# A change to a kernel

A Trainium2 kernel in raw Bass. Each change is traced through the code before it is run; then its result is given, and at the end why.

## The inputs

The reference program's inputs, by name, type and shape:

~~~text
L0_attn_hidden_states: float32 [2, 1024, 512]
L0_attn_Wq: float32 [512, 512]
L0_attn_Wk: float32 [128, 512]
L0_attn_Wv: float32 [128, 512]
L0_attn_Wo: float32 [512, 512]
L0_ffn_base_w: float32 [512, 512]
L0_ffn_base_b: float32 [512]
L0_ffn_A: float32 [64, 512]
L0_ffn_B: float32 [16, 512, 64]
L0_ffn_router_w: float32 [16, 512]
~~~

## The kernel

This version passes the check below.

~~~python
from contextlib import ExitStack
import numpy as np
import concourse.bass as bass
from concourse import mybir
ALU = mybir.AluOpType
ACT = mybir.ActivationFunctionType
AX_X = mybir.AxisListType.X
F32 = mybir.dt.float32
BF16 = mybir.dt.bfloat16
P = 128
BANK = 512
BATCH, SEQ, HID = 2, 1024, 512
HEADS, KV_HEADS, HEAD_DIM = 32, 8, 16
HALF = HEAD_DIM // 2
GROUP = HEADS // KV_HEADS
RANK, EXPERTS = 64, 16
TOKENS = BATCH * SEQ
TILES = TOKENS // P
KC = HID // P
CHUNK = BANK
CHUNKS = TOKENS // CHUNK
CT = CHUNK // P
QT = SEQ // P
STEPS = BATCH * KV_HEADS
ZC = EXPERTS * RANK // P
MASKED = -1.0e38
SCALE = HEAD_DIM ** -0.5
LN_EPS = 1e-5
TOP_EPS = 1e-6
LORA_SCALING = 32.0 / 64.0
QUERY_PARTS = (0, 0, 0, 1, 1, 2)
KEY_PARTS = (0, 1, 2, 0, 1, 0)
TERMS = len(QUERY_PARTS) * HEAD_DIM
SHIFT_PARTS = 2
ROWS = TERMS + SHIFT_PARTS
POSITIONS = [(c, j, max(0, P * j - BANK * c)) for c in range(SEQ // BANK) for j in range((c + 1) * BANK // P)]
NPOS = len(POSITIONS)
LAST_OF_HALF = [max(v for v, p in enumerate(POSITIONS) if p[0] == c) for c in range(2)]
FIRST_OF_HALF = [min(v for v, p in enumerate(POSITIONS) if p[0] == c) for c in range(2)]
MAX_UNITS = [(i, h, k0, min(BANK, P * (i + 1) - k0), k0 + BANK >= P * (i + 1))
             for i in range(QT) for h in range(GROUP) for k0 in range(0, P * (i + 1), BANK)]
NMAX = len(MAX_UNITS)
MAX_AT = range(2, 10)
MAX_PER = NMAX // len(MAX_AT)
P_SLOTS = 3
S_CREDIT = 2
START = 1
P_CREDIT = 3
def project(nc, T, DR):
    with ExitStack() as ctx:
        def sb(name, shape, dt=F32):
            return ctx.enter_context(nc.sbuf_tensor(name, shape, dt))
        def sem(name):
            return ctx.enter_context(nc.semaphore(name))
        ps = ctx.enter_context(nc.psum_tensor("prj_ps", [P, 8, BANK], F32))
        x = sb("x", [P, 2, CT, HID])
        xnT = sb("xnT", [P, 2, KC, CHUNK])
        wq = sb("wq", [P, KC, HID])
        wk = sb("wk", [P, KC, KV_HEADS * HEAD_DIM])
        wvr = sb("wvr", [P, KC, KV_HEADS * HEAD_DIM + EXPERTS])
        wa = sb("wa", [P, KC, P])
        cos = sb("cos", [P, SEQ])
        sin = sb("sin", [P, SEQ])
        stats = sb("stats", [P, CT, 6])
        mv = sb("mv", [P, CT, 2])
        std = sb("std", [P, CT])
        rstd = sb("rstd", [P, CT])
        prod = sb("prod", [P, 4, CHUNK])
        rot = sb("rot", [P, 2, 2, CHUNK])
        parts = sb("parts", [P, 2, 3, 2, CHUNK], BF16)
        spare = T["oT"][:, :, :].rearrange("p t n -> p (t n)")
        def take(*shape):
            nonlocal spare
            n = int(np.prod(shape))
            names = "abcd"[:len(shape)]
            v = spare[:, 0:n]
            spare = spare[:, n:]
            if len(shape) > 1:
                v = v.rearrange(f"p ({' '.join(names)}) -> p {' '.join(names)}", **dict(zip(names, shape)))
            return v
        rest = take(2, 2, CHUNK)
        logit = take(TILES, EXPERTS)
        rt = take(10, TILES, EXPERTS)
        rs = take(8, TILES)
        place = take(TILES, EXPERTS)
        combT = take(2, P)
        x_in = [sem(f"x_in{i}") for i in range(2)]
        w_in = sem("w_in")
        w2_in = sem("w2_in")
        rope_in = sem("rope_in")
        masks_made = sem("masks_made")
        ln_step = sem("ln_step")
        var_ready = sem("var_ready")
        std_ready = sem("std_ready")
        xn_ready = sem("xn_ready")
        tr_done = sem("tr_done")
        xt_ready = sem("xt_ready")
        xd_out = [sem(f"xd_out{i}") for i in range(2)]
        qk_proj = sem("qk_proj")
        rope_read = sem("rope_read")
        rope_add = sem("rope_add")
        hi_ready = sem("hi_ready")
        rest_ready = sem("rest_ready")
        mid_ready = sem("mid_ready")
        low_ready = sem("low_ready")
        parts_out = [sem(f"parts_out{i}") for i in range(2)]
        va_proj = sem("va_proj")
        va_read = sem("va_read")
        rt_step = sem("rt_step")
        shifted = sem("shifted")
        expd = sem("expd")
        comb_ready = sem("comb_ready")
        comb_tr = sem("comb_tr")
        comb_copied = sem("comb_copied")
        comb_out = sem("comb_out")
        NR = 3
        block = ctx.enter_context(nc.Block())
        def rot_rows(r):
            return P if r % NR < 2 else KV_HEADS * HALF
        @block.sync
        def _(sp):
            def load_x(ck):
                if ck >= 2:
                    sp.wait_ge(tr_done, ck - 1)
                sp.dma_start(x[:, ck % 2], DR["x"][CHUNK * ck:CHUNK * (ck + 1), :].rearrange(
                    "(t p) n -> p t n", p=P)).then_inc(x_in[ck % 2], 16)
            load_x(0)
            for dst, src in ((wq, "wq"), (wk, "wk"), (wvr, "wvr"), (wa, "wa")):
                sp.dma_start(dst[:, :, :], DR[src].rearrange("(c p) n -> p c n", p=P)).then_inc(w_in, 16)
            load_x(1)
            sp.dma_start(cos[:, :], DR["cos"]).then_inc(rope_in, 16)
            sp.dma_start(sin[:, :], DR["sin"]).then_inc(rope_in, 16)
            for dst, src in ((T["base"], "base"), (T["wB"], "wB"), (T["wo"], "wo")):
                sp.dma_start(dst[:, :, :], DR[src].rearrange("(c p) n -> p c n", p=P)).then_inc(w2_in, 16)
            sp.dma_start(T["bias"][:, :], DR["bias"].to_broadcast([P, HID])).then_inc(w2_in, 16)
            for ck in range(CHUNKS):
                b, off = divmod(ck * CHUNK, SEQ)
                sp.wait_ge(xt_ready, KC * (ck + 1))
                for t in range(CT):
                    sp.dma_start(DR["xn_tiles"][CT * ck + t],
                                 xnT[:, ck % 2, :, P * t:P * (t + 1)]).then_inc(xd_out[ck % 2], 16)
                if ck + 2 < CHUNKS:
                    load_x(ck + 2)
                for k in range(NR):
                    r = NR * ck + k
                    rows = rot_rows(r)
                    for part, ready in enumerate((hi_ready, mid_ready, low_ready)):
                        sp.wait_ge(ready, r + 1)
                        for o in range(2):
                            if k < 2:
                                dst = DR["q_parts"][part, b, 16 * k:16 * k + 16, HALF * o:HALF * (o + 1),
                                                    off:off + CHUNK]
                            else:
                                dst = DR["k_parts"][b, :, part, HALF * o:HALF * (o + 1), off:off + CHUNK]
                            sp.dma_start(dst, parts[0:rows, r % 2, part, o, :]).then_inc(parts_out[r % 2], 16)
            for half in range(2):
                sp.wait_ge(comb_copied, half + 1)
                sp.dma_start(DR["combine"][half * P:(half + 1) * P, :], combT[:, half, :]).then_inc(comb_out, 16)
            sp.wait_ge(comb_out, 32)
            sp.wait_ge(w2_in, 64)
            n0, n1 = (NR * CHUNKS + 1) // 2, NR * CHUNKS // 2
            sp.wait_ge(parts_out[0], 96 * n0)
            sp.wait_ge(parts_out[1], 96 * n1)
            for i in range(2):
                sp.wait_ge(xd_out[i], 16 * CT * CHUNKS // 2)
        @block.gpsimd
        def _(pool):
            ident, identb, seen, late = T["ident"], T["identb"], T["max_mask"], T["exp_mask"]
            pool.memset(ident[:, :], 0.0).then_inc(masks_made, 1)
            pool.memset(seen[:, :], 0.0).then_inc(masks_made, 1)
            pool.memset(late[:, :], 0.0).then_inc(masks_made, 1)
            pool.memset(rt[:, 9], 0.0).then_inc(masks_made, 1)
            pool.wait_ge(masks_made, 4)
            pool.affine_select(out=ident[:, :], in_=ident[:, :], compare_op=ALU.not_equal, fill=1.0, base=0,
                               pattern=[[-1, P]], channel_multiplier=1).then_inc(masks_made, 1)
            pool.affine_select(out=seen[:, BANK - P:BANK], in_=seen[:, BANK - P:BANK], compare_op=ALU.is_ge,
                               fill=MASKED, base=0, pattern=[[-1, P]], channel_multiplier=1).then_inc(masks_made, 1)
            pool.affine_select(out=late[:, :], in_=late[:, :], compare_op=ALU.is_ge, fill=MASKED, base=0,
                               pattern=[[1, P]], channel_multiplier=-1).then_inc(masks_made, 1)
            pool.iota(place[:, :, :], pattern=[[0, TILES], [-1, EXPERTS]], base=EXPERTS, channel_multiplier=0,
                      allow_small_or_imprecise_dtypes=True).then_inc(masks_made, 1)
            pool.wait_ge(masks_made, 5)
            pool.tensor_copy(identb[:, :], ident[:, :]).then_inc(masks_made, 1)
            for r in range(NR * CHUNKS):
                rows, s = rot_rows(r), r % 2
                pool.wait_ge(hi_ready, r + 1)
                if r >= 2:
                    pool.wait_ge(low_ready, r - 1)
                pool.tensor_tensor(rest[0:rows, s], rot[0:rows, s], parts[0:rows, s, 0],
                                   ALU.subtract).then_inc(rest_ready, 1)
                pool.wait_ge(mid_ready, r + 1)
                pool.wait_ge(rest_ready, r + 1)
                pool.tensor_tensor(parts[0:rows, s, 2], rest[0:rows, s], parts[0:rows, s, 1],
                                   ALU.subtract).then_inc(low_ready, 1)
        @block.tensor
        def _(pe):
            def product(out, lhsT, rhs):
                for c in range(KC):
                    ins = pe.matmul(out, lhsT(c), rhs(c), start=(c == 0), stop=(c == KC - 1))
                return ins
            pe.wait_ge(masks_made, 9)
            for ck in range(CHUNKS):
                s = ck % 2
                if ck:
                    pe.wait_ge(va_read, 3 * ck)
                    pe.wait_ge(rope_read, NR * ck)
                for t in range(CT):
                    pe.wait_ge(xn_ready, CT * ck + t + 1)
                    for c in range(KC):
                        ins = pe.transpose(ps[:, c, P * t:P * (t + 1)], x[:, s, t, P * c:P * (c + 1)],
                                           T["ident"][:, :])
                ins.then_inc(tr_done, 1)
                if ck == 0:
                    pe.wait_ge(w_in, 64)
                pe.wait_ge(xt_ready, KC * (ck + 1))
                for k in range(2):
                    if ck:
                        pe.wait_ge(rope_read, NR * (ck - 1) + k + 1)
                    for o in range(2):
                        ins = product(ps[:, 4 + 2 * k + o, :],
                                      lambda c: wq[:, c, P * (2 * k + o):P * (2 * k + o + 1)],
                                      lambda c: xnT[:, s, c, :])
                    ins.then_inc(qk_proj, 1)
                product(ps[:, 0, :], lambda c: wk[:, c, :], lambda c: xnT[:, s, c, :]).then_inc(qk_proj, 1)
                product(ps[:, 1, :], lambda c: wa[:, c, :], lambda c: xnT[:, s, c, :]).then_inc(va_proj, 1)
                W = KV_HEADS * HEAD_DIM + EXPERTS
                for t in range(CT):
                    ins = product(ps[:, 2 + t // 2, W * (t % 2):W * (t % 2 + 1)],
                                  lambda c: xnT[:, s, c, P * t:P * (t + 1)], lambda c: wvr[:, c, :])
                    if t % 2:
                        ins.then_inc(va_proj, 1)
            pe.wait_ge(comb_ready, 1)
            pe.wait_ge(va_read, 3 * CHUNKS)
            for half in range(2):
                ins = pe.transpose(ps[:, half, 0:P],
                                   rt[:, 8, 8 * half:8 * half + 8, :].rearrange("p t e -> p (t e)"), T["ident"][:, :])
            ins.then_inc(comb_tr, 1)
        @block.scalar
        def _(act):
            def root(ck):
                act.wait_ge(var_ready, ck + 1)
                if ck:
                    act.wait_ge(xn_ready, CT * ck)
                act.activation(std[:, :], mv[:, :, 1], ACT.Sqrt).then_inc(std_ready, 1)
            root(0)
            for ck in range(CHUNKS):
                s = ck % 2
                b, off = divmod(ck * CHUNK, SEQ)
                act.wait_ge(tr_done, ck + 1)
                if ck >= 2:
                    act.wait_ge(xd_out[s], 16 * CT * (ck // 2))
                for c in range(2):
                    act.copy(xnT[:, s, c, :], ps[:, c, :]).then_inc(xt_ready, 1)
                if ck + 1 < CHUNKS:
                    root(ck + 1)
                for k in range(NR):
                    r = NR * ck + k
                    rows, q = rot_rows(r), r % 2
                    act.wait_ge(rope_add, 2 * (r + 1))
                    if r >= 2:
                        act.wait_ge(parts_out[q], 96 * (r // 2))
                    act.copy(parts[0:rows, q, 0], rot[0:rows, q]).then_inc(hi_ready, 1)
                    act.wait_ge(rest_ready, r + 1)
                    act.copy(parts[0:rows, q, 1], rest[0:rows, q]).then_inc(mid_ready, 1)
                act.wait_ge(va_proj, 3 * ck + 1)
                act.copy(T["hT"][:, CHUNK * ck:CHUNK * (ck + 1)], ps[:, 1, :]).then_inc(va_read, 1)
                W, V = KV_HEADS * HEAD_DIM + EXPERTS, KV_HEADS * HEAD_DIM
                for d in range(2):
                    act.wait_ge(va_proj, 3 * ck + 2 + d)
                    pair = ps[:, 2 + d, 0:2 * W].rearrange("p (t n) -> p t n", t=2)
                    tile = off // P + 2 * d
                    for t in range(2):
                        ins = act.copy(T["v"][:, b, :, tile + t, :],
                                       pair[:, t, 0:V].rearrange("p (g d) -> p g d", g=KV_HEADS))
                    ins = act.copy(logit[:, CT * ck + 2 * d:CT * ck + 2 * d + 2, :], pair[:, :, V:W])
                    ins.then_inc(va_read, 1)
            act.wait_ge(shifted, 1)
            act.activation(rt[:, 1], rt[:, 0], ACT.Exp).then_inc(expd, 1)
            act.wait_ge(comb_tr, 1)
            for half in range(2):
                act.copy(combT[:, half, :], ps[:, half, 0:P]).then_inc(comb_copied, 1)
        @block.vector
        def _(dve):
            ln = [0]
            def norm_chunk(ck):
                s = ck % 2
                dve.wait_ge(x_in[s], 16 * (ck // 2 + 1))
                if ck:
                    dve.wait_ge(xn_ready, CT * ck)
                for t in range(CT):
                    dve.bn_stats(stats[:, t, :], x[:, s, t, :]).then_inc(ln_step, 1)
                ln[0] += CT
                dve.wait_ge(ln_step, ln[0])
                for t in range(CT):
                    dve.bn_aggr(mv[:, t, :], stats[:, t, :]).then_inc(ln_step, 1)
                ln[0] += CT
                dve.wait_ge(ln_step, ln[0])
                dve.tensor_scalar(mv[:, :, 1], mv[:, :, 1], LN_EPS, None, ALU.add).then_inc(var_ready, 1)
                dve.wait_ge(std_ready, ck + 1)
                dve.reciprocal(rstd[:, :], std[:, :]).then_inc(ln_step, 1)
                ln[0] += 1
                dve.wait_ge(ln_step, ln[0])
                for t in range(CT):
                    dve.tensor_scalar(x[:, s, t, :], x[:, s, t, :], mv[:, t, 0:1], rstd[:, t:t + 1],
                                      ALU.subtract, ALU.mult).then_inc(xn_ready, 1)
            norm_chunk(0)
            for ck in range(CHUNKS):
                s = ck % 2
                off = ck * CHUNK % SEQ
                dve.wait_ge(tr_done, ck + 1)
                if ck >= 2:
                    dve.wait_ge(xd_out[s], 16 * CT * (ck // 2))
                for c in range(2, KC):
                    dve.tensor_copy(xnT[:, s, c, :], ps[:, c, :]).then_inc(xt_ready, 1)
                if ck + 1 < CHUNKS:
                    norm_chunk(ck + 1)
                if ck == 0:
                    dve.wait_ge(rope_in, 32)
                for k in range(NR):
                    r = NR * ck + k
                    rows, q = rot_rows(r), r % 2
                    dve.wait_ge(qk_proj, r + 1)
                    if r:
                        dve.wait_ge(rope_add, 2 * r)
                    if k < 2:
                        first, second, lo = ps[:, 4 + 2 * k, :], ps[:, 5 + 2 * k, :], 0
                    else:
                        first, second, lo = ps[0:rows, 0, :], ps[rows:2 * rows, 0, :], rows
                    ct, st = cos[0:rows, off:off + CHUNK], sin[0:rows, off:off + CHUNK]
                    ct2, st2 = cos[lo:lo + rows, off:off + CHUNK], sin[lo:lo + rows, off:off + CHUNK]
                    dve.tensor_tensor(prod[0:rows, 0], first, ct, ALU.mult)
                    dve.tensor_tensor(prod[0:rows, 1], second, st2, ALU.mult)
                    dve.tensor_tensor(prod[0:rows, 2], second, ct2, ALU.mult)
                    dve.tensor_tensor(prod[0:rows, 3], first, st, ALU.mult).then_inc(rope_read, 1)
                    dve.wait_ge(rope_read, r + 1)
                    if r >= 2:
                        dve.wait_ge(rest_ready, r - 1)
                        dve.wait_ge(hi_ready, r - 1)
                    dve.tensor_tensor(rot[0:rows, q, 0], prod[0:rows, 0], prod[0:rows, 1],
                                      ALU.subtract).then_inc(rope_add, 1)
                    dve.tensor_tensor(rot[0:rows, q, 1], prod[0:rows, 2], prod[0:rows, 3],
                                      ALU.add).then_inc(rope_add, 1)
            steps = [0]
            def link(ins):
                steps[0] += 1
                ins.then_inc(rt_step, 1)
                dve.wait_ge(rt_step, steps[0])
            def wide(a):
                return a.unsqueeze(2).to_broadcast([P, TILES, EXPERTS])
            dve.wait_ge(va_read, 3 * CHUNKS)
            link(dve.tensor_reduce(rs[:, 0], logit[:, :, :], AX_X, ALU.max))
            dve.tensor_tensor(rt[:, 0], logit[:, :, :], wide(rs[:, 0]), ALU.subtract).then_inc(shifted, 1)
            dve.wait_ge(expd, 1)
            link(dve.tensor_reduce(rs[:, 1], rt[:, 1], AX_X, ALU.add))
            link(dve.reciprocal(rs[:, 2], rs[:, 1]))
            link(dve.tensor_tensor(rt[:, 2], rt[:, 1], wide(rs[:, 2]), ALU.mult))
            dve.wait_ge(masks_made, 9)
            for best, weights in ((0, 2), (1, 4)):
                link(dve.tensor_reduce(rs[:, 3 + best], rt[:, weights], AX_X, ALU.max))
                link(dve.tensor_tensor(rt[:, 5], rt[:, weights], wide(rs[:, 3 + best]), ALU.is_equal))
                link(dve.tensor_tensor(rt[:, 5], rt[:, 5], place[:, :, :], ALU.mult))
                link(dve.tensor_reduce(rs[:, 5], rt[:, 5], AX_X, ALU.max))
                link(dve.tensor_tensor(rt[:, 6 + best], rt[:, 5], wide(rs[:, 5]), ALU.is_equal))
                if best == 0:
                    link(dve.scalar_tensor_tensor(out=rt[:, 4], in0=rt[:, 6], scalar=-2.0, in1=rt[:, 2],
                                                  op0=ALU.mult, op1=ALU.add))
            link(dve.scalar_tensor_tensor(out=rs[:, 6], in0=rs[:, 3], scalar=TOP_EPS, in1=rs[:, 4],
                                          op0=ALU.add, op1=ALU.add))
            link(dve.reciprocal(rs[:, 7], rs[:, 6]))
            link(dve.tensor_tensor(rt[:, 6], rt[:, 6], rt[:, 7], ALU.add))
            link(dve.tensor_tensor(rt[:, 6], rt[:, 6], rt[:, 2], ALU.mult))
            dve.scalar_tensor_tensor(out=rt[:, 8], in0=rt[:, 6], scalar=LORA_SCALING, in1=wide(rs[:, 7]),
                                     op0=ALU.mult, op1=ALU.mult).then_inc(comb_ready, 1)
def attend(nc, T, DR):
    with ExitStack() as ctx:
        def sb(name, shape, dt=F32):
            return ctx.enter_context(nc.sbuf_tensor(name, shape, dt))
        def sem(name):
            return ctx.enter_context(nc.semaphore(name))
        score = ctx.enter_context(nc.psum_tensor("score", [P, 2, 2, BANK], F32))
        value = ctx.enter_context(nc.psum_tensor("value", [P, BANK], F32))
        rowmax = ctx.enter_context(nc.psum_tensor("rowmax", [P, 2, BANK], F32))
        ffn = ctx.enter_context(nc.psum_tensor("ffn", [P, BANK], F32))
        q = sb("q", [P, 2, GROUP, SEQ], BF16)
        k = sb("k", [P, 2, SEQ], BF16)
        prob = sb("prob", [P, P_SLOTS, GROUP, BANK])
        vg = sb("vg", [P, 2, QT, 2 * HEAD_DIM])
        xt = sb("xt", [P, 2, KC, P])
        cb = sb("cb", [P, 2, ZC, P])
        z = sb("z", [P, 2, ZC, P])
        heads = sb("heads", [P, 2, BANK])
        raw = sb("raw", [P, SEQ])
        total = sb("total", [P, SEQ])
        inv = sb("inv", [P, SEQ])
        max_lo = sb("max_lo", [P, GROUP, QT // 2])
        max_hi = sb("max_hi", [P, GROUP, QT])
        shift = sb("shift", [GROUP * QT, SHIFT_PARTS, P], BF16)
        stack_in = [sem(f"stack_in{i}") for i in range(2)]
        stack_free = sem("stack_free")
        ones_made = sem("ones_made")
        passed = sem("passed")
        passed_sp = sem("passed_sp")
        xt_in = [sem(f"xt_in{i}") for i in range(2)]
        cb_in = [sem(f"cb_in{i}") for i in range(2)]
        shift_in = sem("shift_in")
        max_ready = sem("max_ready")
        max_read = sem("max_read")
        max_done = sem("max_done")
        max_tr = sem("max_tr")
        shift_hi = sem("shift_hi")
        shift_split = sem("shift_split")
        qk_ready = sem("qk_ready")
        exp_done = sem("exp_done")
        pv_done = sem("pv_done")
        vg_ready = sem("vg_ready")
        z_ready = sem("z_ready")
        ffn_done = sem("ffn_done")
        ffn_read = sem("ffn_read")
        heads_ready = sem("heads_ready")
        heads_in = [sem(f"heads_in{i}") for i in range(2)]
        inv_ready = sem("inv_ready")
        norm_done = sem("norm_done")
        block = ctx.enter_context(nc.Block())
        def steps(eng, body):
            with eng.Fori(0, STEPS // 2 - 1) as t:
                for par in range(2):
                    body(t, par, True, True)
            for par in range(2):
                body(STEPS // 2 - 1, par, par == 0, False)
        @block.sync
        def _(sp):
            def load_stack(g, par):
                for n, part in ((3, 0), (2, 1), (1, 2)):
                    row = QUERY_PARTS.index(part) * HEAD_DIM
                    for i in range(n):
                        sp.dma_start(q[row + 16 * i:row + 16 * i + 16, par],
                                     DR["q_parts_g"][part, bass.ds(g, 1)].rearrange("g h d s -> (g d) h s"))\
                            .then_inc(stack_in[par], 16)
                for n, row in ((3, 0), (2, 3), (1, 5)):
                    sp.dma_start(k[16 * row:16 * (row + n), par],
                                 DR["k_parts_g"][bass.ds(g, 1), 0:n].rearrange("g n d s -> (g n d) s"))\
                        .then_inc(stack_in[par], 16)
            def load_ffn(g, par):
                sp.dma_start(xt[:, par], DR["xn_tiles"][bass.ds(g, 1)].rearrange("g p c n -> (g p) c n"))\
                    .then_inc(xt_in[par], 16)
                for e in range(2):
                    src = DR["combine_t"][bass.ds(g, 1), :, e, :].to_broadcast([P // 2, ZC, P])
                    sp.dma_start(cb[P // 2 * e:P // 2 * (e + 1), par], src).then_inc(cb_in[par], 16)
            def send_shift(g, par):
                sp.wait_ge(shift_split, g + 1)
                for i in range(SHIFT_PARTS):
                    sp.dma_start(q[TERMS + i:TERMS + i + 1, par], shift[:, i, :]).then_inc(shift_in, 16)
            def send_heads(t, par, c):
                n = 2 * t + par
                sp.wait_ge(heads_ready, 2 * n + c + 1 + START)
                rows = GROUP * HEAD_DIM
                for i, dst in enumerate((raw, total)):
                    for h in range(GROUP):
                        sp.dma_start(dst[rows * par + 16 * h:rows * par + 16 * h + 16, BANK * c:BANK * (c + 1)],
                                     heads[32 * h + 16 * i:32 * h + 16 * i + 16, c, :]).then_inc(heads_in[c], 16)
            load_stack(0, 0)
            load_ffn(0, 0)
            load_stack(1, 1)
            send_shift(0, 0)
            def body(t, par, more, more2):
                n = 2 * t + par
                if more:
                    sp.wait_ge(ffn_done, n + START)
                    sp.wait_ge(z_ready, n + START)
                    sp.sem_inc(passed_sp, 1)
                    load_ffn(n + 1, 1 - par)
                sp.wait_ge(norm_done, t + START)
                send_heads(t, par, 0)
                if more:
                    send_shift(n + 1, 1 - par)
                if more2:
                    sp.wait_ge(stack_free, n + 1)
                    sp.sem_inc(passed_sp, 1)
                    load_stack(n + 2, par)
                send_heads(t, par, 1)
            steps(sp, body)
            sp.wait_ge(norm_done, STEPS // 2 + START)
        @block.tensor
        def _(pe):
            def maxima(g, lo, hi, first=False):
                par = maxima.par
                for m in range(lo, hi):
                    i, h, k0, w, _ = MAX_UNITS[m]
                    if not (first and m < 2):
                        pe.wait_ge(max_read, NMAX * g + m - 1)
                    if m == 0 and not first:
                        pe.wait_ge(shift_split, g)
                    pe.matmul(rowmax[:, m % 2, 0:w], q[0:TERMS, par, h, P * i:P * (i + 1)],
                              k[0:TERMS, par, k0:k0 + w], start=True, stop=True).then_inc(max_ready, 1)
            def transpose_maxima(g):
                pe.wait_ge(max_done, g + 1)
                pe.transpose(rowmax[0:GROUP * QT, 0, 0:P], max_hi[:, :, :].rearrange("p h i -> p (h i)"),
                             T["ident"][:, :]).then_inc(max_tr, 1)
            def values(n, par, v):
                c, j, q0 = POSITIONS[v]
                pe.wait_ge(exp_done, 2 * NPOS * n + 2 * v + 2 + S_CREDIT)
                if v == 0:
                    pe.wait_ge(vg_ready, n + 1)
                if v in FIRST_OF_HALF:
                    pe.wait_ge(heads_ready, 2 * n + c + START)
                for h in range(GROUP):
                    ins = pe.matmul(value[32 * h:32 * h + 32, q0:BANK], vg[:, par, j, :],
                                    prob[:, v % P_SLOTS, h, 0:BANK - q0],
                                    start=(v in FIRST_OF_HALF), stop=(v in LAST_OF_HALF))
                ins.then_inc(pv_done, 1)
            def feed_forward(t, par, lo, hi):
                n = 2 * t + par
                for i in range(lo, hi):
                    if i == 0:
                        pe.wait_ge(ffn_read, n + START)
                        pe.wait_ge(xt_in[par], 16 * (t + 1))
                    if i == KC:
                        pe.wait_ge(z_ready, n + 1 + START)
                    lhsT, rhs = (xt[:, par, i, :], T["base"][:, i, :]) if i < KC else \
                        (z[:, par, i - KC, :], T["wB"][:, i - KC, :])
                    ins = pe.matmul(ffn[:, :], lhsT, rhs, start=(i == 0), stop=(i == KC + ZC - 1))
                if hi == KC + ZC:
                    ins.then_inc(ffn_done, 1)
            def body(t, par, more, more2):
                n = 2 * t + par
                pe.wait_ge(shift_in, 16 * SHIFT_PARTS * (n + 1))
                maxima.par = 1 - par
                for v, (c, j, q0) in enumerate(POSITIONS):
                    w = BANK - q0
                    for pair in range(2):
                        u = 2 * v + pair
                        pe.wait_ge(exp_done, 2 * NPOS * n + u - 1 + S_CREDIT)
                        for hh in range(2):
                            diagonal = P * j >= BANK * c
                            ins = pe.matmul(score[:, u % 2, hh, 0:w], k[0:ROWS, par, P * j:P * (j + 1)],
                                            q[0:ROWS, par, 2 * pair + hh, BANK * c + q0:BANK * (c + 1)],
                                            start=True, stop=not diagonal)
                            if v == NPOS - 1 and u == 2 * NPOS - 1 and hh == 1:
                                ins.then_inc(stack_free, 1)
                            if diagonal:
                                ins = pe.matmul(score[:, u % 2, hh, 0:P], T["identb"][:, :], T["exp_mask"][:, :],
                                                start=False, stop=True)
                        ins.then_inc(qk_ready, 1)
                    if v:
                        values(n, par, v - 1)
                    if more and v in MAX_AT:
                        if v == MAX_AT[0]:
                            nxt = t + par
                            pe.wait_ge(stack_in[1 - par], 144 * (nxt + 1))
                        maxima(n + 1, MAX_PER * (v - MAX_AT[0]), MAX_PER * (v - MAX_AT[0] + 1))
                    if v < 2:
                        feed_forward(t, par, 2 * v, 2 * v + 2)
                    if v == NPOS - 2:
                        if more:
                            transpose_maxima(n + 1)
                        feed_forward(t, par, 4, 8)
                    if v == NPOS - 1:
                        feed_forward(t, par, 8, 12)
                values(n, par, NPOS - 1)
            maxima.par = 0
            pe.wait_ge(ones_made, 3)
            pe.wait_ge(stack_in[0], 144)
            maxima(0, 0, NMAX, first=True)
            transpose_maxima(0)
            steps(pe, body)
        @block.scalar
        def _(act):
            def copy_heads(n, c):
                act.wait_ge(pv_done, NPOS * n + LAST_OF_HALF[c] + 1 + P_CREDIT)
                act.wait_ge(heads_in[c], 128 * n + START)
                act.copy(heads[:, c, :], value[:, :]).then_inc(heads_ready, 1)
            def body(t, par, more, more2):
                n = 2 * t + par
                for v, (c, j, q0) in enumerate(POSITIONS):
                    w = BANK - q0
                    for pair in range(2):
                        u = 2 * v + pair
                        act.wait_ge(qk_ready, 2 * NPOS * n + u + 1)
                        if pair == 0:
                            act.wait_ge(pv_done, NPOS * n + v - 2 + P_CREDIT)
                        act.activation(prob[:, v % P_SLOTS, 2 * pair:2 * pair + 2, 0:w],
                                       score[:, u % 2, :, 0:w], ACT.Exp, scale=SCALE).then_inc(exp_done, 1)
                    if v == FIRST_OF_HALF[1]:
                        copy_heads(n, 0)
                copy_heads(n, 1)
            steps(act, body)
        @block.gpsimd
        def _(pool):
            pool.memset(vg[:, :, :, :], 1.0).then_inc(ones_made, 1)
            pool.wait_ge(ones_made, 1)
            pool.memset(q[TERMS:P, :, :, :], 1.0).then_inc(ones_made, 1)
            pool.wait_ge(ones_made, 2)
            pool.memset(k[TERMS:P, :, :], 1.0).then_inc(ones_made, 1)
            pool.sem_inc(exp_done, S_CREDIT)
            pool.sem_inc(pv_done, P_CREDIT)
            for s in (ffn_done, ffn_read, z_ready, heads_ready, norm_done, *heads_in):
                pool.sem_inc(s, START)
            pool.wait_ge(ones_made, 3)
            def prepare(g, par, t_in):
                pool.tensor_copy(vg[:, par, :, 0:HEAD_DIM], T["v_g"][:, bass.ds(g, 1)].rearrange(
                    "p g t d -> p (g t) d")).then_inc(vg_ready, 1)
                pool.wait_ge(cb_in[par], 32 * (t_in + 1))
                pool.tensor_tensor(z[:, par], T["hT"][:, bass.ts(g, P)].unsqueeze(1).to_broadcast([P, ZC, P]),
                                   cb[:, par], ALU.mult).then_inc(z_ready, 1)
            prepare(0, 0, 0)
            def body(t, par, more, more2):
                n = 2 * t + par
                if more:
                    pool.wait_ge(pv_done, NPOS * n + P_CREDIT)
                    pool.wait_ge(ffn_done, n + START)
                    prepare(n + 1, 1 - par, t + par)
                if par:
                    pool.wait_ge(inv_ready, t + 1)
                    pool.tensor_tensor(T["oT"][:, bass.ds(t, 1)].rearrange("p t n -> p (t n)"), raw[:, :], inv[:, :], ALU.mult).then_inc(norm_done, 1)
            steps(pool, body)
        @block.vector
        def _(dve):
            def maxima(g):
                for m, (i, h, k0, w, last) in enumerate(MAX_UNITS):
                    dve.wait_ge(max_ready, NMAX * g + m + 1)
                    if last:
                        dve.sem_inc(passed, 1)
                    s = rowmax[:, m % 2, 0:w]
                    if last:
                        ins = dve.tensor_tensor_reduce(s, s, T["max_mask"][:, BANK - w:BANK], 1.0, MASKED,
                                                       ALU.add, ALU.max, max_hi[:, h, i:i + 1])
                    else:
                        ins = dve.tensor_reduce(max_lo[:, h, i - QT // 2:i - QT // 2 + 1], s, AX_X, ALU.max)
                    ins.then_inc(max_read, 1)
                dve.wait_ge(max_read, NMAX * (g + 1))
                hi = max_hi[:, :, QT // 2:QT]
                dve.tensor_tensor(hi, hi, max_lo[:, :, :], ALU.max).then_inc(max_done, 1)
                dve.wait_ge(max_tr, g + 1)
                dve.wait_ge(shift_in, 16 * SHIFT_PARTS * g)
                m = rowmax[0:GROUP * QT, 0, 0:P]
                dve.tensor_scalar(shift[:, 0, :], m, -1.0, None, ALU.mult).then_inc(shift_hi, 1)
                dve.wait_ge(shift_hi, g + 1)
                dve.scalar_tensor_tensor(out=shift[:, 1, :], in0=m, scalar=-1.0, in1=shift[:, 0, :],
                                         op0=ALU.mult, op1=ALU.subtract).then_inc(shift_split, 1)
            def body(t, par, more, more2):
                n = 2 * t + par
                if more:
                    maxima(n + 1)
                dve.wait_ge(ffn_done, n + 1 + START)
                y = T["y"][:, bass.ds(n, 1)].rearrange("p t n -> p (t n)")
                dve.tensor_tensor(y, ffn[:, :], T["bias"][:, :], ALU.add).then_inc(ffn_read, 1)
                if par:
                    for c in range(2):
                        dve.wait_ge(heads_in[c], 128 * (n + 1) + START)
                    dve.wait_ge(norm_done, t + START)
                    dve.reciprocal(inv[:, :], total[:, :]).then_inc(inv_ready, 1)
            maxima(0)
            steps(dve, body)
def finish(nc, T, DR, out):
    NB = 4
    with ExitStack() as ctx:
        def sb(name, shape, dt=F32):
            return ctx.enter_context(nc.sbuf_tensor(name, shape, dt))
        def sem(name):
            return ctx.enter_context(nc.semaphore(name))
        ps = ctx.enter_context(nc.psum_tensor("out_ps", [P, NB, BANK], F32))
        xr = sb("xr", [P, TILES, HID])
        res = sb("res", [P, NB, HID])
        gated = sb("gated", [P, 2, HID])
        xr_in = sem("xr_in")
        attn_ready = sem("attn_ready")
        gate_ready = sem("gate_ready")
        gate_used = sem("gate_used")
        res_ready = sem("res_ready")
        res_out = [sem(f"res_out{i}") for i in range(NB)]
        block = ctx.enter_context(nc.Block())
        @block.sync
        def _(sp):
            sp.dma_start(xr[:, :, :], DR["x"].rearrange("(t p) n -> p t n", p=P)).then_inc(xr_in, 16)
            for t in range(TILES):
                sp.wait_ge(res_ready, t + 1)
                sp.dma_start(out[P * t:P * (t + 1), :], res[:, t % NB, :]).then_inc(res_out[t % NB], 16)
            for i in range(NB):
                sp.wait_ge(res_out[i], 16 * (TILES // NB))
        @block.tensor
        def _(pe):
            for t in range(TILES):
                if t >= NB:
                    pe.wait_ge(gate_used, t - NB + 1)
                b, tile = divmod(t, QT)
                for c in range(KC):
                    ins = pe.matmul(ps[:, t % NB, :], T["oT"][:, KC * b + c, P * tile:P * (tile + 1)],
                                    T["wo"][:, c, :], start=(c == 0), stop=(c == KC - 1))
                ins.then_inc(attn_ready, 1)
        @block.scalar
        def _(act):
            for t in range(TILES):
                act.activation(T["y"][:, t, :], T["y"][:, t, :], ACT.Silu).then_inc(gate_ready, 1)
        @block.vector
        def _(dve):
            dve.wait_ge(xr_in, 16)
            for t in range(TILES):
                dve.wait_ge(attn_ready, t + 1)
                dve.wait_ge(gate_ready, t + 1)
                if t >= 2:
                    dve.wait_ge(res_ready, t - 1)
                dve.tensor_tensor(gated[:, t % 2, :], ps[:, t % NB, :], T["y"][:, t, :], ALU.mult)\
                    .then_inc(gate_used, 1)
                dve.wait_ge(gate_used, t + 1)
                if t >= NB:
                    dve.wait_ge(res_out[t % NB], 16 * (t // NB))
                dve.tensor_tensor(res[:, t % NB, :], gated[:, t % 2, :], xr[:, t, :], ALU.add)\
                    .then_inc(res_ready, 1)
def build(nc, ins, out):
    DR = dict(ins)
    QSZ = [3, BATCH, HEADS, HEAD_DIM, SEQ]
    KSZ = [BATCH, KV_HEADS, 3, HEAD_DIM, SEQ]
    DR["q_parts"] = nc.dram_tensor("q_parts", QSZ, BF16, kind="Internal").ap()
    DR["k_parts"] = nc.dram_tensor("k_parts", KSZ, BF16, kind="Internal").ap()
    DR["xn_tiles"] = nc.dram_tensor("xn_tiles", [TILES, P, KC, P], F32, kind="Internal").ap()
    DR["combine"] = nc.dram_tensor("combine", [TILES * EXPERTS, P], F32, kind="Internal").ap()
    DR["q_parts_g"] = DR["q_parts"].rearrange("n b (g h) d s -> n (b g) h d s", h=GROUP)
    DR["k_parts_g"] = DR["k_parts"].rearrange("b g n d s -> (b g) n d s")
    DR["combine_t"] = DR["combine"].rearrange("(t j e) n -> t j e n", t=TILES, e=2)
    with ExitStack() as ctx:
        def sb(name, shape, dt=F32):
            return ctx.enter_context(nc.sbuf_tensor(name, shape, dt))
        T = {
            "ident": sb("ident", [P, P]),
            "identb": sb("identb", [P, P], BF16),
            "max_mask": sb("max_mask", [P, BANK]),
            "exp_mask": sb("exp_mask", [P, P], BF16),
            "base": sb("base", [P, KC, HID]),
            "wB": sb("wB", [P, ZC, HID]),
            "wo": sb("wo", [P, KC, HID]),
            "bias": sb("bias", [P, HID]),
            "v": sb("v", [P, BATCH, KV_HEADS, QT, HEAD_DIM]),
            "hT": sb("hT", [P, TOKENS]),
            "y": sb("y", [P, TILES, HID]),
            "oT": sb("oT", [P, STEPS // 2, SEQ]),
        }
        T["v_g"] = T["v"][:, :, :, :, :].rearrange("p b g t d -> p (b g) t d")
        project(nc, T, DR)
        attend(nc, T, DR)
        finish(nc, T, DR, out)
def kernel(**inputs):
    import numpy as np
    import concourse.bacc as bacc
    from concourse.bass_utils import run_bass_kernel_spmd
    x = np.asarray(inputs["L0_attn_hidden_states"])
    wq, wk, wv, wo = (np.asarray(inputs["L0_attn_" + n]) for n in ("Wq", "Wk", "Wv", "Wo"))
    base, bias, A, B, router = (np.asarray(inputs["L0_ffn_" + n]) for n in ("base_w", "base_b", "A", "B", "router_w"))
    q_rows = wq.reshape(2, HEADS // 2, 2, HALF, HID).transpose(0, 2, 1, 3, 4).reshape(HID, HID)
    k_rows = wk.reshape(KV_HEADS, 2, HALF, HID).transpose(1, 0, 2, 3).reshape(KV_HEADS * HEAD_DIM, HID)
    freq = np.float32(1.0) / np.float32(10000.0) ** (
        np.arange(0, HEAD_DIM, 2, dtype=np.float32) / np.float32(HEAD_DIM))
    angle = np.outer(np.arange(SEQ, dtype=np.float32), freq).T
    arrays = {
        "x": x.reshape(TOKENS, HID),
        "wq": q_rows.T, "wk": k_rows.T,
        "wvr": np.concatenate([wv.T, router.T], axis=1),
        "wa": np.concatenate([A.T, A.T], axis=1),
        "base": base.T,
        "wB": B.transpose(0, 2, 1).reshape(EXPERTS * RANK, HID),
        "wo": wo.T, "bias": bias.reshape(1, HID),
        "cos": np.tile(np.cos(angle), (P // HALF, 1)),
        "sin": np.tile(np.sin(angle), (P // HALF, 1)),
    }
    nc = bacc.Bacc("TRN2", target_bir_lowering=False, num_devices=1)
    feeds, ins = {}, {}
    for name, a in arrays.items():
        a = np.ascontiguousarray(a)
        feeds[f"in_{name}"] = a
        ins[name] = nc.dram_tensor(f"in_{name}", a.shape, mybir.dt.from_np(a.dtype), kind="ExternalInput").ap()
    out = nc.dram_tensor("out", (TOKENS, HID), F32, kind="ExternalOutput").ap()
    build(nc, ins, out)
    r = run_bass_kernel_spmd(nc, [feeds], core_ids=[0])
    return r.results[0]["out"].reshape(BATCH, SEQ, HID)
~~~

## The check

Each version is built for the chip and then run in the instruction-level simulator with its race detector on. The run must end, and the outputs must be finite and agree with the reference within bounds. A version can fail by a data race, a semaphore race, a deadlock, NaN or inf, wrong values, a read of memory that it has not written, or a refusal by the build. The simulator fills memory that was never written with NaN and refuses most reads of bytes that still belong to an earlier tile.

## Change 1, to the kernel above

~~~diff
--- before.py
+++ after.py
@@ -41,9 +41,36 @@
              for i in range(QT) for h in range(GROUP) for k0 in range(0, P * (i + 1), BANK)]
 NMAX = len(MAX_UNITS)
 MAX_AT = range(2, 10)
-MAX_PER = NMAX // len(MAX_AT)
+FFN_AT = {0: [0, 1], 1: [2, 3], NPOS - 2: [4, 5, 6, 7], NPOS - 1: [8, 9, 10, 11]}
+TRANSPOSE_AT = 5
+def plan_tensor_engine():
+    items = []
+    for v, (c, j, q0) in enumerate(POSITIONS):
+        stages = FFN_AT.get(v, [])
+        half = len(stages) // 2
+        spread = v in MAX_AT
+        for pair in range(2):
+            items.append((v, pair, None, 2 * (BANK - q0), spread))
+            items += [(v, None, f, 4 * BANK, spread) for f in stages[half * pair:half * (pair + 1)]]
+        if v:
+            items.append((v - 1, None, None, 4 * (BANK - POSITIONS[v - 1][2]), spread))
+    items.append((NPOS - 1, None, None, 0, False))
+    columns = sum(cost for *_, cost, spread in items if spread)
+    reads = [w + 64 for _, _, _, w, _ in MAX_UNITS]
+    plan, m, spent = [], 0, 0
+    for v, pair, stage, cost, spread in items:
+        lo = m
+        if spread:
+            while m < NMAX and sum(reads[:m]) <= sum(reads) * spent / columns:
+                m += 1
+            spent += cost
+        elif spent:
+            m = NMAX
+        plan.append((v, pair, stage, lo, m))
+    return plan
 P_SLOTS = 3
 S_CREDIT = 2
+PE_PLAN = plan_tensor_engine()
 START = 1
 P_CREDIT = 3
 def project(nc, T, DR):
@@ -521,42 +548,38 @@
                     ins = pe.matmul(ffn[:, :], lhsT, rhs, start=(i == 0), stop=(i == KC + ZC - 1))
                 if hi == KC + ZC:
                     ins.then_inc(ffn_done, 1)
+            def scores(n, par, v, pair):
+                c, j, q0 = POSITIONS[v]
+                u = 2 * v + pair
+                pe.wait_ge(exp_done, 2 * NPOS * n + u - 1 + S_CREDIT)
+                diagonal = P * j >= BANK * c
+                for hh in range(2):
+                    ins = pe.matmul(score[:, u % 2, hh, 0:BANK - q0], k[0:ROWS, par, P * j:P * (j + 1)],
+                                    q[0:ROWS, par, 2 * pair + hh, BANK * c + q0:BANK * (c + 1)],
+                                    start=True, stop=not diagonal)
+                    if u == 2 * NPOS - 1 and hh == 1:
+                        ins.then_inc(stack_free, 1)
+                    if diagonal:
+                        ins = pe.matmul(score[:, u % 2, hh, 0:P], T["identb"][:, :], T["exp_mask"][:, :],
+                                        start=False, stop=True)
+                ins.then_inc(qk_ready, 1)
             def body(t, par, more, more2):
                 n = 2 * t + par
                 pe.wait_ge(shift_in, 16 * SHIFT_PARTS * (n + 1))
                 maxima.par = 1 - par
-                for v, (c, j, q0) in enumerate(POSITIONS):
-                    w = BANK - q0
-                    for pair in range(2):
-                        u = 2 * v + pair
-                        pe.wait_ge(exp_done, 2 * NPOS * n + u - 1 + S_CREDIT)
-                        for hh in range(2):
-                            diagonal = P * j >= BANK * c
-                            ins = pe.matmul(score[:, u % 2, hh, 0:w], k[0:ROWS, par, P * j:P * (j + 1)],
-                                            q[0:ROWS, par, 2 * pair + hh, BANK * c + q0:BANK * (c + 1)],
-                                            start=True, stop=not diagonal)
-                            if v == NPOS - 1 and u == 2 * NPOS - 1 and hh == 1:
-                                ins.then_inc(stack_free, 1)
-                            if diagonal:
-                                ins = pe.matmul(score[:, u % 2, hh, 0:P], T["identb"][:, :], T["exp_mask"][:, :],
-                                                start=False, stop=True)
-                        ins.then_inc(qk_ready, 1)
-                    if v:
-                        values(n, par, v - 1)
-                    if more and v in MAX_AT:
-                        if v == MAX_AT[0]:
-                            nxt = t + par
-                            pe.wait_ge(stack_in[1 - par], 144 * (nxt + 1))
-                        maxima(n + 1, MAX_PER * (v - MAX_AT[0]), MAX_PER * (v - MAX_AT[0] + 1))
-                    if v < 2:
-                        feed_forward(t, par, 2 * v, 2 * v + 2)
-                    if v == NPOS - 2:
-                        if more:
+                for v, pair, stage, lo, hi in PE_PLAN:
+                    if more and hi > lo:
+                        if lo == 0:
+                            pe.wait_ge(stack_in[1 - par], 144 * (t + par + 1))
+                        maxima(n + 1, lo, hi)
+                    if pair is not None:
+                        scores(n, par, v, pair)
+                    elif stage is not None:
+                        if more and stage == TRANSPOSE_AT:
                             transpose_maxima(n + 1)
-                        feed_forward(t, par, 4, 8)
-                    if v == NPOS - 1:
-                        feed_forward(t, par, 8, 12)
-                values(n, par, NPOS - 1)
+                        feed_forward(t, par, stage, stage + 1)
+                    else:
+                        values(n, par, v)
             maxima.par = 0
             pe.wait_ge(ones_made, 3)
             pe.wait_ge(stack_in[0], 144)
~~~

### Trace

1. Hunks in order.
- Constants: `MAX_PER` goes; `FFN_AT`, `TRANSPOSE_AT = 5`, `plan_tensor_engine()` and `PE_PLAN` arrive. This is host-side Python only.
- `scores(n, par, v, pair)`: holds the score matmuls; touches PSUM `score`, SBUF `q`, `k`, `identb`, `exp_mask`, semaphores `exp_done`, `stack_free`, `qk_ready`.
- `body` on the tensor queue: walks `PE_PLAN`; moves matmuls into `rowmax` and `ffn`, the transpose into `rowmax` slot 0, and the waits on `stack_in`, `max_read`, `shift_split`, `ffn_read`, `xt_in`, `z_ready`, `max_done`.
- No other engine's code changes, and no allocation changes.

2. Constants by hand. `POSITIONS` has 12 entries with q0 = 0,128,256,384 for c=0 and 0,0,0,0,0,128,256,384 for c=1. `FIRST_OF_HALF` is [0,4] and `LAST_OF_HALF` is [3,11]. `MAX_UNITS` has 16 + 32 = 48 entries. `FFN_AT` keys are 0, 1, 10, 11, and its stages run 0..11 = KC + ZC = 4 + 8. `MAX_PER` had one reader, the removed block. Every name the planner uses (`POSITIONS`, `NPOS`, `BANK`, `MAX_UNITS`, `NMAX`, `MAX_AT`, `FFN_AT`) is defined above the call.

3. Item list. v=0: pair 0, stage 0, pair 1, stage 1. v=1: pair 0, stage 2, pair 1, stage 3, values 0. v=2..9: pair 0, pair 1, values v-1. v=10: pair 0, stages 4, 5, pair 1, stages 6, 7, values 9. v=11: pair 0, stages 8, 9, pair 1, stages 10, 11, values 10. Then values 11. Every score pair, stage and value position occurs once. Pair 0 and stage 0 are tested with `is not None`, so the zeros do not fall through to `values`.

4. Does the planner cover all 48 maxima once and in order? `columns` = 13312 + 13312 = 26624; `sum(reads)` = 18432 + 3072 = 21504. Items of v<2 have `spent` 0 and `spread` False, so lo = hi = 0. Item (2, pair 0): threshold 0, 0 <= 0, hi = 1. Item (2, pair 1): spent 512, threshold 413; sums 192, 384 pass and 576 does not, hi = 3. values(1): threshold 827, hi = 5. The last spread item, values(8): spent 24576, threshold 19849; sum of 45 is 19776 and passes, sum of 46 is 20352 and stops, hi = 46. Item (10, pair 0): `elif spent: m = NMAX`, range 46..48. Later items have lo = hi = 48. The ranges tile 0..48.

5. Is the `stack_in` wait still ahead of the first read of `q[.., 1-par]`? Only item (2, pair 0) has lo = 0 with hi > lo. It waits `144 * (t + par + 1)`. `load_stack` issues 6 + 3 = 9 DMAs, 144 per load. For par=0, step 2t+1 is load t+1 of its parity; for par=1, step 2t+2 is load t+2. Both equal t+par+1, the full count.

6. Could that earlier wait deadlock? The load for step n+1 is issued in SP body n-1 after `stack_free` n, which tensor body n-1 gives. Before it SP needs `ffn_done` and `z_ready` n-1+START, `norm_done`, `heads_ready` for half 0 of step n-1, and `shift_split` n+1, all of which follow from work of steps up to n-1. Nothing asks for a score of step n at v=2, so the wait can be met.

7. `rowmax` slots. Unit m waits `max_read` >= 48g + m - 1, so unit m-2, the last user of slot m%2, has been read. Unit 0 also waits `shift_split` g, after the vector reads of the transposed block in slot 0. The vector engine reaches `maxima(n+1)` after body n-1, which for odd n-1 waits on `heads_in` of step n-1; that needs values 11 of step n-1, already issued on the tensor queue, the scalar copies and SP sends. No step there waits for tensor work of step n behind the maxima. So spreading units among scores only stalls the queue.

8. Transpose. It moves from before stage 4 to after stage 4 of v=10. All 48 units are issued before scores (10, pair 0), and `max_done` n+2 comes from the vector engine after them. New question: stage 4 waits `z_ready` n+1+START first; does z for step n depend on this transpose? `prepare(n)` runs in pool body n-1, after `ffn_done` n-1+START, `pv_done` of step n-2 and `cb_in` from SP body n-1; a preceding `inv_ready` belongs to step n-2. None needs the transpose for n+1. Its read of `max_hi` and write of slot 0 stay behind `max_done`, and the next writer of slot 0 is behind `shift_split`.

9. Feed-forward moves. Stage 0 now sits between the two score pairs of v=0. `ffn_read` n+START comes from vector body n-1 after `ffn_done` of step n-1; `xt_in` comes from SP body n-1. Neither needs pair 1 of step n. `stage, stage + 1` gives start at i=0, stop at 11, and `hi == KC + ZC` only for stage 11, so `ffn_done` rises once per step. Does interleaving break accumulation? The Trainium skill's PSUM page says a first matmul clears bits over its own bank and quadrants; `score` 4 banks, `value` 1, `rowmax` 2 and `ffn` 1 make eight separate banks, so no other group clears the `ffn` bits.

10. `ffn_done` is now given before values 10 and 11. Does some reader lean on the old order? SP's `load_ffn` overwrites only `xt`/`cb`, and waits `z_ready` for `cb`. Pool's writes of `vg` in body n+1 wait `pv_done` 12(n+1)+P_CREDIT separately, and that count includes values 11 of step n. The vector add reads only `ffn`. Closed.

11. `scores`. The wait `u - 1 + S_CREDIT` means exponentials 0..u-2 are done, freeing slot u%2. For u=23 (j=7, diagonal) `stack_free` sits on the last matmul that reads `q` and `k`, and `qk_ready` on the mask matmul after it. The tensor page states that matmuls start and complete in program order, so reads of `q[.., par]` are over at the increment; later maxima would touch 1-par only, and none remain by then.

12. Values. values(v-1) still follows both pairs of v. Scalar position v waits for values up to v-3. values(4), after scores of v=5, needs `heads_ready` 2n+1+START, which scalar gives after position 4 and values(3); values(3) follows scores of v=4. No cycle. In the peeled last body `more` is False: maxima, `stack_in` and transpose are skipped, and scores, stages and values remain.

13. Operands, dtypes and shapes match the former calls, and no new buffer is read. The riskiest move is the maxima starting ahead of the v=2 scores, reading `q` and `k` of the next step; the `stack_in[1 - par]` wait at lo = 0 closes it. Second is the transpose behind the `z_ready` wait, closed by `prepare(n)` running in pool body n-1. No fault was found; the forecast is a pass.

Verdict before the run: it passes the check (chance of passing: 93 in 100).

### Result

The version passed the check.

## Why change 1 passed

A near version deadlocked:

~~~text
DeadlockException: Deadlock detected!
simulate(): machine quiescent with 16 timeline(s) still parked — deadlock:
  Core 0: DVE waits for PE, PE waits for DVE.
  The program has branches, so an instruction said to be still to come may never run.
  Core 0: DVE is stuck at I-3559 (EventSemaphore, just before kernel.py:649): max_ready (Sem143) is 91 and must be >= 92. PE I-1379 (Matmult, kernel.py:521) adds 1 on each pass of its loop, and PE is stuck in that loop at I-1695; 143 more instructions would add to it.
[cut]
~~~

From that version to this one:

~~~diff
--- before.py
+++ after.py
@@ -42,31 +42,30 @@
 NMAX = len(MAX_UNITS)
 MAX_AT = range(2, 10)
-MAX_PER = NMAX // len(MAX_AT)
+FFN_AT = {0: [0, 1], 1: [2, 3], NPOS - 2: [4, 5, 6, 7], NPOS - 1: [8, 9, 10, 11]}
+TRANSPOSE_AT = 5
 def plan_tensor_engine():
     items = []
     for v, (c, j, q0) in enumerate(POSITIONS):
-        w = BANK - q0
-        ff = {0: range(0, 2), 1: range(2, 4), NPOS - 2: range(4, 8), NPOS - 1: range(8, 12)}.get(v, ())
-        ff = list(ff)
-        items.append((v, 0, None, 2 * w))
-        items += [(v, None, f, 4 * BANK) for f in ff[:len(ff) // 2]]
-        items.append((v, 1, None, 2 * w))
-        items += [(v, None, f, 4 * BANK) for f in ff[len(ff) // 2:]]
+        stages = FFN_AT.get(v, [])
+        half = len(stages) // 2
+        spread = v in MAX_AT
+        for pair in range(2):
+            items.append((v, pair, None, 2 * (BANK - q0), spread))
+            items += [(v, None, f, 4 * BANK, spread) for f in stages[half * pair:half * (pair + 1)]]
         if v:
-            items.append((v - 1, None, None, 4 * (BANK - POSITIONS[v - 1][2])))
-    items.append((NPOS - 1, None, None, 0))
-    spread = [i for i, (v, pair, stage, cost) in enumerate(items) if v in MAX_AT]
-    total = sum(items[i][3] for i in spread)
+            items.append((v - 1, None, None, 4 * (BANK - POSITIONS[v - 1][2]), spread))
+    items.append((NPOS - 1, None, None, 0, False))
+    columns = sum(cost for *_, cost, spread in items if spread)
     reads = [w + 64 for _, _, _, w, _ in MAX_UNITS]
     plan, m, spent = [], 0, 0
-    for i, (v, pair, stage, cost) in enumerate(items):
+    for v, pair, stage, cost, spread in items:
         lo = m
-        if i in spread:
-            while m < NMAX and sum(reads[:m]) <= sum(reads) * spent / total:
+        if spread:
+            while m < NMAX and sum(reads[:m]) <= sum(reads) * spent / columns:
                 m += 1
             spent += cost
-        elif i > spread[-1]:
+        elif spent:
             m = NMAX
-        plan.append((v, pair, lo, m, stage, None))
+        plan.append((v, pair, stage, lo, m))
     return plan
 P_SLOTS = 3
@@ -569,15 +568,15 @@
                 pe.wait_ge(shift_in, 16 * SHIFT_PARTS * (n + 1))
                 maxima.par = 1 - par
-                for v, pairs, lo, hi, stages, before in PE_PLAN:
+                for v, pair, stage, lo, hi in PE_PLAN:
                     if more and hi > lo:
                         if lo == 0:
                             pe.wait_ge(stack_in[1 - par], 144 * (t + par + 1))
                         maxima(n + 1, lo, hi)
-                    if pairs is not None:
-                        scores(n, par, v, pairs)
-                    elif stages is not None:
-                        if v == NPOS - 2 and more and stages == KC:
+                    if pair is not None:
+                        scores(n, par, v, pair)
+                    elif stage is not None:
+                        if more and stage == TRANSPOSE_AT:
                             transpose_maxima(n + 1)
-                        feed_forward(t, par, stages, stages + 1)
+                        feed_forward(t, par, stage, stage + 1)
                     else:
                         values(n, par, v)
~~~

The easiest break is the tensor queue reaching `transpose_maxima(n + 1)` before all 48 maxima matmuls are issued. Its `pe.wait_ge(max_done, g + 1)` needs the vector engine to consume all 48. `spread = v in MAX_AT`, taken from the loop position, together with `elif spent: m = NMAX`, prevents that. The item values(8), last in the queue at position 9, ends the spread at 46, and the first item of position 10 takes 46..48, ahead of every stage there.

The near version tested the item's own `v`, and a values item carries `v - 1`. So `spread` left out values(1) and took in values(9), which is queued after stages 4 to 7. `elif i > spread[-1]` therefore gave the remainder out only after values(9).

At its values(8) item, `spent` is 23040 of 26624. The threshold is about 18609; 42 units sum to 18048 and 43 to 18624, so hi = 43. With 48 from `maxima(0, 0, NMAX, first=True)`, `max_ready` stops at 91, and the vector engine needs 92, as the message says.

The tensor queue is likely parked on the transpose's `max_done` wait, placed there by `stages == KC`; the printed message does not name that semaphore. Moving the transpose to stage 5 alone would still precede values(9) (not run). The deciding rule, that an in-order queue cannot wait for work behind its own wait, follows from code and message.

On a chip. No chip run of this version is shown, and a pass in the simulator leaves that open.

The trace in hindsight. The forecast was right. Step 4 decides it with step 8: ranges tile 0..48, ending "range 46..48" at the first score pair of position 10, so "All 48 units are issued before scores (10, pair 0)". Recounted: thresholds 413, 827 and 19849, sums 19776 and 20352, and total 21504 all hold. No step that bears on the verdict is false; step 10's "reads only `ffn`" leaves out `T["bias"]`, which the vector add also reads and which nothing here rewrites. Step 13 ranked the `stack_in` wait as the riskiest place, whereas the near version broke at the transpose's `max_done` wait, which step 8 had closed. The result settles the deadlock doubts of steps 6, 7, 8 and 12 for the simulated run.

To carry over. When a planner redistributes matmuls along one engine's queue, compute the index at which the last of them is issued and check that it precedes every wait on that queue that needs them all. Check too whether an item's label is its queue position or, as with `v - 1`, something else.
